# A change to a kernel

A Trainium2 kernel in raw Bass. Each change is traced through the code before it is run; then its result is given, and at the end why.

## The inputs

From the reference program:

~~~python
kernel_name = 'mk_decoder_postln_d1_seqx_r4_81aeb2'
~~~

The reference program's inputs, by name, type and shape:

~~~text
x: float32 [8, 112, 256]
ctx_1024: float32 [8, 375, 256]
mask_1x1xSxS2_ik0: int32 [1, 1, 112, 375]
L0_attn_w_qkv: float32 [256, 3072]
L0_attn_w_out: float32 [1024, 256]
L0_attn_b_out: float32 [256]
L0_xattn_Wq: float32 [256, 256]
L0_xattn_bq: float32 [256]
L0_xattn_Wk: float32 [256, 256]
L0_xattn_bk: float32 [256]
L0_xattn_Wv: float32 [256, 256]
L0_xattn_bv: float32 [256]
L0_xattn_Wo: float32 [256, 256]
L0_xattn_bo: float32 [256]
L0_ffn_up: float32 [8, 512, 256]
L0_ffn_gate: float32 [8, 512, 256]
L0_ffn_down: float32 [8, 256, 512]
L0_ffn_router: float32 [8, 256]
L0_ffn_w_up_s: float32 [512, 256]
L0_ffn_w_gate_s: float32 [512, 256]
L0_ffn_w_down_s: float32 [256, 512]
~~~

## The kernel

This version passes the check below. Parts that the changes do not touch are left out, as marked.

~~~python
from contextlib import ExitStack
import concourse.bass as bass
from concourse import mybir
dt = mybir.dt
F32, F32R, BF16, I32, U32 = dt.float32, dt.float32r, dt.bfloat16, dt.int32, dt.uint32
ALU = mybir.AluOpType
ACT = mybir.ActivationFunctionType
AX = mybir.AxisListType
B, S, C = 8, 112, 256
KC = C // 128
H = 16
D1 = 64
INNER = H * D1
G1 = 4
S2 = 375
KT = 3
SK = S2 // KT
D2 = C // H
VP = 32
E, HID = 8, 512
HT = HID // 128
T = B * S
TILE = 128
ROUTED_TILES = (T - E) // TILE + E
EPS = 1e-5
MASKED = 1e30
STRIPS = 4
GROUPS = H // STRIPS
SLOTS = B * GROUPS
RING = 2 * STRIPS
FEWEST_TILES = -(-T // TILE)
EXTRA_TILES = ROUTED_TILES - FEWEST_TILES
PAIRS = B // 2
NT = T // TILE
S_PAIR = 2 * S
WARM = 3
def build(nc, a, out):
    ctx = ExitStack()
    with ctx:
        def sb(name, shape, d=F32):
            return ctx.enter_context(nc.sbuf_tensor(name, shape, d))
        def sem(name):
            return ctx.enter_context(nc.semaphore(name))
        def sems(name, n):
            return [sem(f"{name}_{j}") for j in range(n)]
        bank = [ctx.enter_context(nc.psum_tensor(f"bank{j}", [128, 512], F32)) for j in range(8)]
        slots_x = nc.dram_tensor("slots_x", (ROUTED_TILES * TILE, C), F32, kind="Internal").ap()
        slots_s = nc.dram_tensor("slots_s", (ROUTED_TILES * TILE, C + 1), F32, kind="Internal").ap()
        ident = sb("ident", [128, 128])
        minus_half = sb("minus_half", [128, 1])
        xres = sb("xres", [128, NT, C])
        x2T = sb("x2T", [128, KC, T])
        wx = sb("wx", [128, 4, KC, C])
        cols = sb("cols", [128, 2, KC])
        rows = sb("rows", [128, 3, C])
        ybuf = sb("ybuf", [128, 2, C])
        stats = sb("stats", [128, 2, 6])
# ... lines 58 to 63 left out
        dns = sb("dns", [128, HT, C])
        blank = sb("blank", [128, C + 1])
        ids = sb("ids", [128, 2], U32)
        UG, DN = KC * 2 * HID, HT * C
        ARENA = E * (UG + DN)
        arena = sb("arena", [128, ARENA])
        top = [0]
        def carve(n):
            top[0] += n
            assert top[0] <= ARENA
            return arena[:, top[0] - n:top[0]]
# ... lines 75 to 77 left out
        v1 = [carve(INNER)[0:S] for _ in range(2)]
        qT = [carve(8 * S_PAIR).rearrange("p (k n) -> p k n", k=8) for _ in range(2)]
        kT = [carve(8 * S_PAIR).rearrange("p (k n) -> p k n", k=8) for _ in range(2)]
        oT1 = carve(8 * T).rearrange("p (k n) -> p k n", k=8)
        by_expert = arena[:, :].rearrange("p (e n) -> p e n", e=E)
        ug = by_expert[:, :, 0:UG].rearrange("p e (k n) -> p e k n", k=KC)
        dn = by_expert[:, :, UG:UG + DN].rearrange("p e (k n) -> p e k n", k=HT)
        nm1 = sb("nm1", [S, H])
        rs1 = sb("rs1", [S, H])
        rc1 = sb("rc1", [S, H])
        mid = sb("mid", [128, 1, 2 * KC * S2])
        ctxT = mid[:, 0, :].rearrange("p (b k n) -> p b k n", b=2, k=KC)
        kT2 = sb("kT2", [128, 2, KC, S2])
        qz = sb("qz", [128, 2, KC, 2, 2, S])
        v2_all = sb("v2", [128, 2 * KT * H * VP])
        v2 = v2_all[0:SK, :].rearrange("p (b k h d) -> p b k h d", b=2, k=KT, h=H)
        qscale = sb("qscale", [128, 2, S_PAIR])
        parity = sb("parity", [128, 2])
        x1T = sb("x1T", [128, KC, T])
        p2_all = sb("p2", [128, RING * S2])
        p2 = [p2_all[0:S, j * S2:(j + 1) * S2] for j in range(RING)]
        pT_all = sb("pT2", [128, RING * KT * S])
        pT2 = pT_all[:, :].rearrange("p (r t n) -> p r t n", r=RING, t=KT)
        nm2 = nm1[0:S, :]
        oT2 = sb("oT2", [128, 4, S])
        o2 = sb("o2", [S, C])
        rc2 = rc1[0:S, :]
        on2T = x1T
        mask_i = sb("mask_i", [S, S2], I32)
        mask0 = sb("mask0", [S, S2])
        allm = sb("allm", [S, 1])
        anym = sb("anym", [S, 1])
        anyw = oT2[0:S, :, :].rearrange("p k n -> p (k n)")[:, 0:128]
        bias = mask0
        p1 = [p2_all[0:S, j * G1 * S:(j + 1) * G1 * S].rearrange("p (k n) -> p k n", k=G1) for j in range(4)]
        pT1 = [pT_all[0:S, j * G1 * S:(j + 1) * G1 * S].rearrange("p (k n) -> p k n", k=G1) for j in range(4)]
        SH = 4 * TILE
# ... lines 115 to 143 left out
        hrT = spent[:, 2 * C:2 * C + HID].rearrange("p (k n) -> p k n", k=HT)
        gr = p2_all[:, 2 * C:2 * C + HID]
        zr = p2_all[:, 0:C]
        shared_r = p2_all[:, 4 * C:5 * C + 1]
        fin = [p2_all[:, j * C:(j + 1) * C] for j in (6, 7)]
        ysh = v2_all[:, 0:NT * (C + 1)].rearrange("p (b n) -> p b n", b=NT)
        mv3 = used[:, 640:642]
        st3 = used[:, 704:710]
# ... lines 152 to 159 left out
        zeroed = sem("zeroed")
        qk_pe, qk_sb, v1_pe, v1_sb = sem("qk_pe"), sem("qk_sb"), sem("v1_pe"), sem("v1_sb")
        scores1 = sems("scores1", 4)
        max1, norm1, turn1, pt1 = sem("max1"), sem("norm1"), sem("turn1"), sem("pt1")
        exp1 = sems("exp1", 4)
        rcp1 = sem("rcp1")
        pv1 = sems("pv1", 2)
        ot1 = sems("ot1", 2)
        wout1 = sem("wout1")
        xb1 = sem("xb1")
        y1, st1, ag1, ve1, rstd1, x1_done = (sem(n) for n in ("y1", "st1", "ag1", "ve1", "rstd1", "x1_done"))
        ctx_loaded = sems("ctx_loaded", 2)
        prep = sem("prep")
        q_any = sem("q_any")
        v2_ones = sem("v2_ones")
        xb2 = sem("xb2")
        x1t_pe, x1t_sb, q_pe, q_sb = (sem(n) for n in ("x1t_pe", "x1t_sb", "q_pe", "q_sb"))
        k_pe, k_sb, v_pe, v_sb = sem("k_pe"), sem("k_sb"), sem("v_pe"), sem("v_sb")
        scores2, max2, exp2, turn2 = sem("scores2"), sem("max2"), sem("exp2"), sem("turn2")
        pt2_act, pt2_dve = sem("pt2_act"), sem("pt2_dve")
        pv2 = sem("pv2")
        ot2 = sem("ot2")
        on_pe, rc_done, on_sb, ont_pe, ont_sb = (sem(n) for n in ("on_pe", "rc_done", "on_sb", "ont_pe", "ont_sb"))
        wo_pe = sem("wo_pe")
        y2, st2, ag2, ve2, rstd2, x2_done = (sem(n) for n in ("y2", "st2", "ag2", "ve2", "rstd2", "x2_done"))
        x2t_pe, x2t_sb = sem("x2t_pe"), sem("x2t_sb")
        lgt_sb = sem("lgt_sb")
        s_logit, s_route, s_incl, s_eload = sem("s_logit"), sem("s_route"), sem("s_incl"), sem("s_eload")
        sh_gu, sh_g, sh_h, sh_y, sh_ysb = (sem(n) for n in ("sh_gu", "sh_g", "sh_h", "sh_y", "sh_ysb"))
        scattered, tokens, shared_out = sem("scattered"), sem("tokens"), sem("shared_out")
        xs_loaded, shared_in = sem("xs_loaded"), sem("shared_in")
        xst_pe, xst_sb, gu_pe, g_sb, h_sb, ht_pe, ht_sb, yr_pe = (
            sem(n) for n in ("xst_pe", "xst_sb", "gu_pe", "g_sb", "h_sb", "ht_pe", "ht_sb", "yr_pe"))
        sum3, ids_sb, stats3, aggr3, ve3s, rstd3, done3, stored = (
            sem(n) for n in ("sum3", "ids_sb", "stats3", "aggr3", "ve3s", "rstd3", "done3", "stored"))
        PE_S1, PE_J1, PE_T1, PE_U1, PE_W1 = bank[0:2], bank[2:4], bank[4], bank[5:7], bank[7]
        PE_S2, PE_V2, PE_M2 = bank[0:STRIPS], bank[5], bank[6]
        PE_T2 = (bank[4], bank[7], PE_S2[0], PE_S2[1])
        PE_L2 = PE_S2[2]
        def head1(g, n):
            return 2 * G1 * (g // 2) + 2 * n + g % 2
        ROUTE_ONEHOT, ROUTE_SLOTS, ROUTE_EXPERTS = 4, 13 + NT, 19 + NT
        def routed_tiles(eng):
            eng.wait_ge(s_route, ROUTE_EXPERTS)
            return eng.value_load(extra_i[0:1, 0:1], min_val=0, max_val=EXTRA_TILES) + FEWEST_TILES
        def width(grp):
            return min(SH, T - grp * SH)
        block = ctx.enter_context(nc.Block())
        @block.sync
        def _(sp):
# ... lines 210 to 218 left out
            for j, n in enumerate(("b_out", "bv", "bo")):
                sp.dma_start(rows[:, j, :], a[n].to_broadcast([128, C])).then_inc(w_loaded["small"], 16)
            sp.dma_start(mask_i[:], a["mask"]).then_inc(w_loaded["mask"], 16)
            sp.dma_start(cols[:, 0, :], a["bq"]).then_inc(w_loaded["small"], 16)
            sp.dma_start(cols[:, 1, :], a["bk"]).then_inc(w_loaded["small"], 16)
            sp.dma_start(routerT[:], a["router"]).then_inc(w_loaded["small"], 16)
            for j, n in enumerate(("wq", "wk", "wv", "wo")):
                sp.dma_start(wx[:, j], a[n]).then_inc(w_loaded["small"], 16)
            for p in range(2):
                sp.dma_start(ctxT[:, p], a["ctxT"][p]).then_inc(ctx_loaded[p], 16)
            sp.dma_start(ugs[:], a["ug"][E]).then_inc(w_loaded["shared"], 16)
            sp.dma_start(dns[:], a["dn"][E]).then_inc(w_loaded["shared"], 16)
            sp.wait_ge(consts, 3)
            for t in range(ROUTED_TILES):
                sp.dma_start(slots_x[t * TILE:(t + 1) * TILE, :], blank[:, 0:C]).then_inc(zeroed, 16)
            for t in range(ROUTED_TILES):
                sp.dma_start(slots_s[t * TILE:(t + 1) * TILE, :], blank[:]).then_inc(zeroed, 16)
            def load_ctx(b):
                sp.wait_ge(v_pe, (b - 2) * KT + KT)
                sp.dma_start(ctxT[:, b % 2], a["ctxT"][b]).then_inc(ctx_loaded[b % 2], 16)
            load_ctx(2)
            sp.wait_ge(wout1, NT)
# ... lines 241 to 245 left out
            def load_tile(t):
                sp.dma_start(xs, slots_x[bass.ds(t * TILE, TILE), :]).then_inc(xs_loaded, 16)
            def load_shared(t):
                sp.dma_start(shared_r, slots_s[bass.ds(t * TILE, TILE), :]).then_inc(shared_in, 16)
# ... lines 250 to 267 left out
            sp.wait_ge(stored, tiles * 16)
            sp.sem_inc(pause, 1)
        @block.gpsimd
        def _(g):
            g.memset(ident[:], 0.0).then_inc(consts, 1)
            g.memset(minus_half[:], -0.5).then_inc(consts, 1)
            g.memset(blank[:, 0:C], 0.0)
            g.iota(blank[:, C:C + 1], pattern=[[0, 1]], base=1 << 20, channel_multiplier=1,
                   allow_small_or_imprecise_dtypes=True).then_inc(consts, 1)
            g.wait_ge(consts, 3)
            g.affine_select(out=ident[:], in_=ident[:], compare_op=ALU.not_equal, fill=1.0, base=0,
                            pattern=[[-1, 128]], channel_multiplier=1).then_inc(consts, 1)
            g.wait_ge(consts, 4)
            g.memset(ones[:], 1.0).then_inc(consts, 1)
            g.memset(v2_all[:], 0.0).then_inc(v2_ones, 1)
            g.wait_ge(v2_ones, 1)
            g.memset(v2[:, :, :, :, D2:D2 + 1], 1.0).then_inc(v2_ones, 1)
            g.wait_ge(consts, 5)
            g.iota(steps7[:], pattern=[[TILE, 7]], base=0, channel_multiplier=0,
                   allow_small_or_imprecise_dtypes=True).then_inc(consts, 1)
            g.iota(eidx[:], pattern=[[1, E]], base=0, channel_multiplier=0,
                   allow_small_or_imprecise_dtypes=True).then_inc(consts, 1)
            g.iota(tiles_i[:], pattern=[[1, ROUTED_TILES]], base=0, channel_multiplier=0,
                   allow_small_or_imprecise_dtypes=True).then_inc(consts, 1)
            g.wait_ge(w_loaded["x"], 16)
            g.wait_ge(w_loaded["small"], 16 * 10)
            def root(p, done):
                g.tensor_tensor(rstd[:, p:p + 1], veps[:, p:p + 1], minus_half[:], ALU.pow).then_inc(done, 1)
            for t in range(NT):
                if t >= 2:
                    g.wait_ge(y1, t - 1)
                g.tensor_tensor(xb[:, t % 2], xres[:, t], rows[:, 0], ALU.add).then_inc(xb1, 1)
                if t >= 1:
                    g.wait_ge(ve1, t)
# ... lines 302 to 304 left out
            def add_bo(t):
                g.wait_ge(x1_done, t + 1)
                if t < 2:
                    g.wait_ge(y1, NT)
                else:
                    g.wait_ge(y2, t - 1)
                g.tensor_tensor(xb[:, t % 2], xres[:, t], rows[:, 2], ALU.add).then_inc(xb2, 1)
            add_bo(0)
            add_bo(1)
# ... lines 314 to 327 left out
            g.iota(ysh[:, :, C:C + 1], pattern=[[TILE, NT]], base=0, channel_multiplier=1,
                   allow_small_or_imprecise_dtypes=True).then_inc(tokens, 1)
            g.wait_ge(tokens, 1)
            for b in range(NT):
# ... lines 332 to 335 left out
            def root3(t, p):
                g.wait_ge(ve3s, t + 1)
                g.tensor_tensor(rs3[:, p:p + 1], ve3[:, p:p + 1], minus_half[:], ALU.pow).then_inc(rstd3, 1)
            def to_out(t, p):
                g.wait_ge(done3, t + 1)
                g.sem_inc(pause, 1)
                g.indirect_dma_start(flat, bass.IndirectOffsetOnAxis(ids[:, p:p + 1], 0), fin[p], None,
                                     bounds_check=T - 1, oob_is_err=False).then_inc(stored, 16)
# ... lines 344 to 349 left out
        def _(pe):
            def project_qk(n):
                i, u = n // 8, n % 8
                if i == 0:
                    if n == 0:
                        pe.wait_ge(xT_loaded[0], 16)
                    if n > 0:
                        pe.wait_ge(w_qk[u], 16)
                elif n == 8:
                    pe.wait_ge(xT_loaded[1], 16)
                if n in (8, 9) or n >= 8 and u in (4, 5) or n >= 16 and u in (0, 1):
                    pe.wait_ge(v1_sb, 2 * (n // 4) - 2 + n % 2 + 1)
                elif n >= 2:
                    pe.wait_ge(qk_sb, n - 1)
                J = PE_J1[n % 2]
                for m in range(2):
                    if n == 0:
                        pe.wait_ge((w_first, w_qk[0])[m], 16)
                    for k in range(KC):
                        mm = pe.matmul(J[:, m * S_PAIR:(m + 1) * S_PAIR], wqk[:, 2 * u + m, k, :], xT[:, i, k, :],
                                       start=(k == 0), stop=(k == KC - 1))
                mm.then_inc(qk_pe, 1)
# ... lines 372 to 400 left out
            def turn(g, b):
                if b == 0:
                    pe.wait_ge(consts, 4)
                pe.wait_ge(norm1, b * 4 + (g + 1))
                if b * 4 + g >= 1:
                    pe.wait_ge(pt1, b * 4 + g)
                for n in range(G1):
                    mm = pe.transpose(PE_T1[0:S, n * S:(n + 1) * S], p1[g][:, n, :], ident[0:S, 0:S])
                mm.then_inc(turn1, 1)
            def value1(pair, b):
# ... lines 411 to 415 left out
                for n in range(G1):
                    for g in (2 * pair, 2 * pair + 1):
                        h = head1(g, n)
                        col = (h // 2 % 4) * S
                        mm = pe.matmul(PE_U1[pair][64 * (h % 2):64 * (h % 2) + 64, col:col + S],
                                       v1[b % 2][:, h * D1:(h + 1) * D1], pT1[g][:, n, :], start=True, stop=True)
                mm.then_inc(pv1[pair], 1)
            def out1(t):
                pe.wait_ge(ot1[1], t + 2)
                pe.wait_ge(ot1[0], t + 2)
                if t == 0:
                    pe.wait_ge(w_loaded["out"], 16)
                    pe.wait_ge(prep, 7)
                else:
                    pe.wait_ge(y1, t)
                for k in range(8):
                    mm = pe.matmul(PE_W1[:, 0:C], oT1[:, k, t * TILE:(t + 1) * TILE], wout[:, k, :], start=(k == 0), stop=(k == 7))
                mm.then_inc(wout1, 1)
            def turn_x1(t, M=PE_M2):
                pe.wait_ge(x1_done, t + 1)
                for k in range(KC):
                    mm = pe.transpose(M[:, k * TILE:(k + 1) * TILE], xres[:, t, k * 128:(k + 1) * 128], ident[:])
                mm.then_inc(x1t_pe, 1)
            def project_q(i, M=PE_M2):
                pe.wait_ge(x1t_sb, 5 if i == 1 else min(-(-(i + 1) * S_PAIR // TILE), NT))
                for m in range(KC):
                    for k in range(KC):
                        mm = pe.matmul(M[:, m * S_PAIR:(m + 1) * S_PAIR], wx[:, 0, k, m * 128:(m + 1) * 128],
                                       x1T[:, k, i * S_PAIR:(i + 1) * S_PAIR], start=(k == 0), stop=(k == KC - 1))
                mm.then_inc(q_pe, 1)
            def project_k(m, b, M=PE_M2):
                if m == 0:
                    pe.wait_ge(ctx_loaded[b % 2], (b // 2 + 1) * 16)
                for k in range(KC):
                    mm = pe.matmul(M[:, 0:S2], wx[:, 1, k, m * 128:(m + 1) * 128], ctxT[:, b % 2, k, :],
                                   start=(k == 0), stop=(k == KC - 1))
                mm.then_inc(k_pe, 1)
            def project_v(t, b, M=PE_M2):
                for k in range(KC):
                    mm = pe.matmul(M[0:SK, 0:C], ctxT[:, b % 2, k, t * SK:(t + 1) * SK], wx[:, 2, k, :],
                                   start=(k == 0), stop=(k == KC - 1))
                mm.then_inc(v_pe, 1)
            def between1(b, c):
                J = PE_J1[c % 2]
                if b < B - 1 and c < 2:
                    project_v1(b + 1, c)
                elif b < B - 2:
                    project_qk(8 + 4 * b + c - 2)
                elif b == B - 2:
                    if c == 2:
                        pe.wait_ge(w_loaded["small"], 16 * 10)
                    if c < 4:
                        pe.wait_ge(v1_sb, 2 * B - 3 + c)
                        project_k(c - 2, 0, J)
                    else:
                        pe.wait_ge(k_sb, c - 3)
                        project_v(c - 4, 0, J)
                elif c < 2:
                    pe.wait_ge(v_sb, c + 1)
                    turn_x1(c, J)
                elif c == 2:
                    pe.wait_ge(x1t_sb, 1)
                    project_v(2, 0, J)
                elif c == 3:
                    project_q(0, J)
                elif c == 4:
                    pe.wait_ge(v_sb, KT)
                    project_k(0, 1, J)
                else:
                    pe.wait_ge(q_sb, 1)
                    project_k(1, 1, J)
            pe.wait_ge(consts, 3)
            for _ in range(WARM):
                pe.matmul(PE_M2[:, 0:C], blank[:, 0:128], blank[:, 0:C], start=True, stop=True)
            for n in range(8):
                project_qk(n)
            for c in range(2):
                project_v1(0, c)
            for b in range(B):
                score1(0, b)
                if b >= 2:
                    out1(b - 2)
                between1(b, 0)
                if b < 2:
                    between1(b, 1)
                score1(1, b)
                if b >= 2:
                    between1(b, 1)
                turn(0, b)
# ... lines 505 to 513 left out
                if b == 1:
                    pe.wait_ge(prep, 5)
                    pe.matmul(PE_W1[:, 0:S], anyw, ident[0:S, 0:S], start=True, stop=True).then_inc(q_any, 1)
            def score2(n):
                b, g = n // GROUPS, n % GROUPS
# ... lines 519 to 523 left out
                else:
                    pe.wait_ge(max2, n * STRIPS)
                if g == 0:
                    pe.wait_ge(q_sb, b // 2 + 1)
                    pe.wait_ge(k_sb, (b + 1) * KC)
                m, par = g // 2, g % 2
                for r in range(STRIPS):
                    rows_r = slice(32 * r, 32 * r + 32)
                    mm = pe.matmul(PE_S2[r][0:S, 0:S2], qz[rows_r, b // 2 % 2, m, par, b % 2, :], kT2[rows_r, b % 2, m, :],
                                   start=True, stop=True)
                mm.then_inc(scores2, 1)
            def turn2_(n, r):
                pe.wait_ge(exp2, n * STRIPS + r + 1)
                if n == 0 and r == 0:
                    pe.wait_ge(pt1, 4 * B)
                elif n == 0 and r == 1:
                    pe.wait_ge(y1, NT)
                elif r == 0:
                    pe.wait_ge(pt2_act, n * 3 - 2)
                elif r == 1:
                    pe.wait_ge(pt2_act, n * 3 - 1)
                elif n + 1 < SLOTS:
                    pe.wait_ge(max2, (n + 1) * STRIPS + r - 1)
                i = n * STRIPS + r
                for t in range(KT):
                    mm = pe.transpose(PE_T2[r][0:SK, t * S:(t + 1) * S], p2[i % RING][:, t * SK:(t + 1) * SK], ident[0:S, 0:S])
                mm.then_inc(turn2, 1)
            def value2(n):
                b, g = n // GROUPS, n % GROUPS
                pe.wait_ge(pt2_act, n * 3 + 3)
                pe.wait_ge(pt2_dve, n + 1)
                if g == 0:
                    pe.wait_ge(v_sb, b * KT + KT)
                    if b == 0:
                        pe.wait_ge(ot1[0], B)
                    else:
                        pe.wait_ge(ot2, b)
                for t in range(KT):
                    for r in range(STRIPS):
                        mm = pe.matmul(PE_V2[VP * r:VP * r + VP, g * S:(g + 1) * S], v2[:, b % 2, t, g * STRIPS + r, :],
                                       pT2[0:SK, (n * STRIPS + r) % RING, t, :], start=(t == 0), stop=(t == KT - 1))
                mm.then_inc(pv2, 1)
            def turn_o(b, M=PE_M2):
                pe.wait_ge(ot2, b + 1)
                for n in range(4):
                    mm = pe.transpose(M[0:S, n * 128:(n + 1) * 128], oT2[:, n, :], ident[:])
                mm.then_inc(on_pe, 1)
            def turn_on(b, M=PE_M2):
                pe.wait_ge(on_sb, b + 1)
                for k in range(KC):
                    mm = pe.transpose(M[:, k * S:(k + 1) * S], o2[:, k * 128:(k + 1) * 128], ident[0:S, 0:S])
                mm.then_inc(ont_pe, 1)
            def out2(t):
                pe.wait_ge(ont_sb, t + 2)
                for k in range(KC):
                    mm = pe.matmul(PE_M2[:, 0:C], on2T[:, k, t * TILE:(t + 1) * TILE], wx[:, 3, k, :], start=(k == 0), stop=(k == KC - 1))
                mm.then_inc(wo_pe, 1)
            def turn_x2(t, M=PE_L2):
                pe.wait_ge(x2_done, t + 1)
                for k in range(KC):
                    mm = pe.transpose(M[:, k * TILE:(k + 1) * TILE], xres[:, t, k * 128:(k + 1) * 128], ident[:])
                mm.then_inc(x2t_pe, 1)
            def between_first(g, place):
# ... lines 587 to 604 left out
            def between(n, place):
                b, g = n // GROUPS, n % GROUPS
                if place == 1:
                    pe.wait_ge(max2, n * STRIPS + 3)
                if b == 0:
                    between_first(g, place)
# ... lines 611 to 644 left out
            def lent_banks_back(n):
                b, g = n // GROUPS, n % GROUPS
                if n >= 2:
                    pe.wait_ge(pt2_act, (n - 1) * 3)
                    pe.wait_ge(pt2_dve, n - 1)
                if g == 1 and b >= 1:
                    pe.wait_ge(v_sb, b * KT + KT)
                if g == 2 and b >= 3:
                    pe.wait_ge(x2t_sb, b - 2)
                if g == 3 and b + 1 < B:
                    pe.wait_ge(v_sb, (b + 1) * KT + 1)
                if g == 0 and b >= 1:
                    pe.wait_ge(v_sb, b * KT + 2)
            for n in range(SLOTS):
                score2(n)
# ... lines 660 to 676 left out
            def logits_first():
                pe.wait_ge(x2t_sb, NT - 1)
                for k in range(KC):
                    for j in range(STRIPS):
                        n = len(range(j, NT - 1, STRIPS))
                        tokens = x2T[:, k, :].rearrange("p (t n) -> p t n", n=TILE)[:, j:NT - 1:STRIPS, :]
                        mm = pe.matmul(bank[0][32 * j:32 * j + 32, 0:n * TILE].rearrange("p (t n) -> p t n", n=TILE), routerT[:, k, :], tokens,
                                       start=(k == 0), stop=(k == KC - 1))
                mm.then_inc(s_logit, 1)
            def logits_rest():
                pe.wait_ge(x2t_sb, NT)
                j = (NT - 1) % STRIPS
                for k in range(KC):
                    mm = pe.matmul(bank[7][32 * j:32 * j + 32, 0:TILE], routerT[:, k, :], x2T[:, k, (NT - 1) * TILE:T],
                                   start=(k == 0), stop=(k == KC - 1))
                mm.then_inc(s_logit, 1)
            def turn_logits(half):
                pe.wait_ge(lgt_sb, half + 1)
                n = 32 * min(STRIPS, NT - half * STRIPS)
                mm = pe.transpose(bank[6][:, half * 128:half * 128 + n], lgT[0:n, half * TILE:(half + 1) * TILE], ident[0:n, 0:n])
                if half:
                    mm.then_inc(s_logit, 1)
            def shared(n, part, ks=range(KC)):
                if part == 0 and n >= 2 and ks[0] == 0:
                    pe.wait_ge(sh_h, n - 1)
                grp, m = n // HT, n % HT
                for k in ks:
                    mm = pe.matmul(bank[2 + 2 * (n % 2) + part][:, 0:width(grp)], ugs[:, k, part * HID + m * 128:part * HID + (m + 1) * 128],
                                   x2T[:, k, grp * SH:grp * SH + width(grp)], start=(k == 0), stop=(k == KC - 1))
                if k == KC - 1:
                    mm.then_inc(sh_gu, 1)
            def shared_down(grp):
                pe.wait_ge(sh_h, (grp + 1) * HT)
                for n in range(width(grp) // TILE):
                    t = grp * 4 + n
                    if t >= 2:
                        pe.wait_ge(sh_ysb, t - 1)
                    for m in range(HT):
                        mm = pe.matmul(bank[6 + t % 2][:, 0:C], hTs[:, m, n * TILE:(n + 1) * TILE], dns[:, m, :],
                                       start=(m == 0), stop=(m == HT - 1))
                    mm.then_inc(sh_y, 1)
# ... lines 718 to 739 left out
            pe.matmul(bank[1][:, NT * E:2 * NT * E], ones[:], onehot.rearrange("p b e -> p (b e)"),
                      start=True, stop=True).then_inc(s_incl, 1)
            shared(2, 1, range(1, 2))
            for n in (3, 4):
# ... lines 744 to 750 left out
            XB, GB, UB, HB, YB = bank[0], bank[2], bank[4], bank[1], bank[6]
            def head_tile(t, first):
                pe.wait_ge(xs_loaded, t * 16 + 16)
                if not first:
                    pe.wait_ge(xst_sb, t)
                for k in range(KC):
                    mm = pe.transpose(XB[:, k * 128:(k + 1) * 128], xs[:, k * 128:(k + 1) * 128], ident[:])
                mm.then_inc(xst_pe, 1)
            def gate(t, e, first):
                pe.wait_ge(xst_sb, t + 1)
                if not first:
                    pe.wait_ge(g_sb, t)
                for k in range(KC):
                    mm = pe.matmul(GB[:, :], xsT[:, k, :], arena[:, bass.ds(e[k], HID)], start=(k == 0), stop=(k == KC - 1))
                mm.then_inc(gu_pe, 1)
            def up(t, e):
                for k in range(KC):
                    mm = pe.matmul(UB[:, :], xsT[:, k, :], arena[:, bass.ds(e[KC + k], HID)], start=(k == 0), stop=(k == KC - 1))
                mm.then_inc(gu_pe, 1)
            def turn_h(t, first):
                pe.wait_ge(h_sb, t + 1)
                if not first:
                    pe.wait_ge(ht_sb, t)
                for m in range(HT):
                    mm = pe.transpose(HB[:, m * 128:(m + 1) * 128], hr[:, m * 128:(m + 1) * 128], ident[:])
                mm.then_inc(ht_pe, 1)
            def down(t, e, first):
                pe.wait_ge(ht_sb, t + 1)
                if first:
                    pe.wait_ge(sh_ysb, NT)
                else:
                    pe.wait_ge(sum3, t)
                for m in range(HT):
                    mm = pe.matmul(YB[:, 0:C], hrT[:, m, :], arena[:, bass.ds(e[m], C)], start=(m == 0), stop=(m == HT - 1))
                mm.then_inc(yr_pe, 1)
            def of_expert(t, offsets):
                e = pe.value_load(expert[0:1, bass.ds(t, 1)], min_val=0, max_val=E - 1)
                return [pe.snap(e * (UG + DN) + o) for o in offsets]
            def gates_ups(t):
                return of_expert(t, [part * HID + k * 2 * HID for part in range(2) for k in range(KC)])
            def downs(t):
                return of_expert(t, [UG + m * C for m in range(HT)])
            head_tile(0, True)
            e = gates_ups(0)
            shared(7, 0)
            shared(7, 1)
            pe.wait_ge(w_experts, 32 * E)
            pe.wait_ge(sh_h, 7)
            gate(0, e, True)
            shared_down(1)
            up(0, e)
            head_tile(1, False)
            def step(t, first, last):
                e = gates_ups(t + 1)
                gate(t + 1, e, False)
                d = downs(t)
                turn_h(t, first)
                up(t + 1, e)
                if not last:
                    head_tile(t + 2, False)
                down(t, d, first)
            step(0, True, False)
            with pe.Fori(1, tiles - 2) as t:
                step(t, False, False)
            step(tiles - 2, False, True)
            d = downs(tiles - 1)
            turn_h(tiles - 1, False)
            down(tiles - 1, d, False)
        @block.scalar
        def _(act):
            def evac_v(c, b):
                act.wait_ge(v1_pe, 2 * b + c + 1)
                if b >= 2:
                    act.wait_ge(pv1[1], b - 1)
                act.activation(v1[b % 2][:, 512 * c:512 * (c + 1)], PE_J1[c][0:S, :], ACT.Copy).then_inc(v1_sb, 1)
            def exps(g, b):
                act.wait_ge(max1, b * 4 + (g + 1))
                if b >= 1:
                    act.wait_ge(turn1, b * 4 + (g - 3))
                for n in range(G1):
                    h = G1 * g + n
                    e = act.activation(p1[g][:, n, :], PE_S1[g % 2][0:S, n * S:(n + 1) * S], ACT.Exp,
                                       bias=nm1[:, h:h + 1], accum_out=rs1[:, h:h + 1])
                e.then_inc(exp1[g], 1)
            def evac_o(half, b):
                act.wait_ge(pv1[half], b + 1)
                act.activation(oT1[:, 4 * half:4 * half + 4, b * S:(b + 1) * S],
                               PE_U1[half][:, 0:4 * S].rearrange("p (k n) -> p k n", k=4), ACT.Copy).then_inc(ot1[half], 1)
            def evac_k(m, b, J=PE_M2):
                act.wait_ge(k_pe, b * KC + (m + 1))
                act.activation(kT2[:, b % 2, m, :], J[:, 0:S2], ACT.Identity, bias=cols[:, 1, m:m + 1]).then_inc(k_sb, 1)
            def evac_x1(t, M=PE_M2):
                act.wait_ge(x1t_pe, t + 1)
                act.activation(x1T[:, :, t * TILE:(t + 1) * TILE], M[:, 0:KC * TILE].rearrange("p (k n) -> p k n", k=KC),
                               ACT.Copy).then_inc(x1t_sb, 1)
            def evac_on(b):
                act.wait_ge(ont_pe, b + 1)
                act.activation(on2T[:, :, b * S:(b + 1) * S], PE_M2[:, 0:KC * S].rearrange("p (k n) -> p k n", k=KC),
                               ACT.Copy).then_inc(ont_sb, 1)
            def evac_x2(t, M=PE_L2):
                act.wait_ge(x2t_pe, t + 1)
                act.activation(x2T[:, :, t * TILE:(t + 1) * TILE], M[:, 0:KC * TILE].rearrange("p (k n) -> p k n", k=KC),
                               ACT.Copy).then_inc(x2t_sb, 1)
# ... lines 854 to 871 left out
                        evac_k(m, 0, PE_J1[m])
                evac_o(0, b)
                if b == B - 1:
                    evac_k(0, 1, PE_J1[0])
                    evac_k(1, 1, PE_J1[1])
                evac_o(1, b)
            def exps2(n, r):
                i = n * STRIPS + r
                act.wait_ge(max2, i + 1)
                act.activation(p2[i % RING], p2[i % RING], ACT.Exp, bias=nm2[:, i % H:i % H + 1], scale=-1.0).then_inc(exp2, 1)
            def evac_pt(n, r):
                i = n * STRIPS + r
                act.wait_ge(turn2, i + 1)
                if n >= 2:
                    act.wait_ge(pv2, n - 1)
                act.activation(pT2[0:SK, i % RING], PE_T2[r][0:SK, 0:KT * S].rearrange("p (k n) -> p k n", k=KT),
                               ACT.Copy).then_inc(pt2_act, 1)
            def before_exps(n):
                b, g = n // GROUPS, n % GROUPS
                if b == 0 and g >= 2:
                    evac_x1(g + 2)
                if g == 1 and 1 <= b < B - 1:
                    evac_k(0, b + 1)
            def between(n, place):
                b, g = n // GROUPS, n % GROUPS
                if (g, place) == (0, 1) and b == 0:
                    evac_x1(2)
                if (g, place) == (1, 0) and b == 0:
                    evac_x1(3)
                if (g, place) == (1, 0) and 1 <= b < B - 1:
                    evac_k(1, b + 1)
# ... lines 903 to 926 left out
            def evac_logits():
                act.wait_ge(s_logit, 1)
                act.activation(lgT[:, 0:TILE], bank[0][:, 0:TILE], ACT.Copy)
                n = 32 * ((NT - 1) % STRIPS)
                act.activation(lgT[0:n, TILE:2 * TILE], bank[0][0:n, TILE:2 * TILE], ACT.Copy).then_inc(lgt_sb, 1)
            def shared_silu(n):
                act.wait_ge(sh_gu, 2 * n + 1)
                if n >= 1:
                    act.wait_ge(sh_h, n)
                act.activation(gs[:, 0:width(n // HT)], bank[2 + 2 * (n % 2)][:, 0:width(n // HT)], ACT.Silu).then_inc(sh_g, 1)
            evac_logits()
            evac_on(B - 1)
            shared_silu(0)
            evac_x2(NT - 1, bank[1])
            for n in range(1, 2 * HT):
                shared_silu(n)
            def tile_silu(t, first):
                act.wait_ge(gu_pe, t * 2 + 1)
                if not first:
                    act.wait_ge(h_sb, t)
                act.activation(gr[:], bank[2][:], ACT.Silu).then_inc(g_sb, 1)
            def evac_h(t, first):
                act.wait_ge(ht_pe, t + 1)
                if not first:
                    act.wait_ge(yr_pe, t)
                act.activation(hrT, bank[1][:].rearrange("p (k n) -> p k n", k=HT), ACT.Copy).then_inc(ht_sb, 1)
            tiles = routed_tiles(act)
            tile_silu(0, True)
# ... lines 955 to 961 left out
        def _(v):
            def evac_qk(n):
                i, u = n // 8, n % 8
                v.wait_ge(qk_pe, n + 1)
                if i >= 2:
                    v.wait_ge(scores1[3], 2 * i - 2)
                dst = (qT if u < 4 else kT)[i % 2][:, 2 * (u % 4):2 * (u % 4) + 2, :]
                v.tensor_scalar(dst, PE_J1[n % 2][:, 0:2 * S_PAIR].rearrange("p (k n) -> p k n", k=2),
                                D1 ** -0.5 if u < 4 else 1.0, None, ALU.mult).then_inc(qk_sb, 1)
            def rowmax(g, b):
                v.wait_ge(scores1[g], b + 1)
                if b >= 1:
                    v.wait_ge(exp1[g], b)
                v.tensor_reduce(nm1[:, G1 * g:G1 * g + G1], PE_S1[g % 2][0:S, 0:G1 * S].rearrange("p (k n) -> p k n", k=G1),
                                AX.X, ALU.max, negate=True).then_inc(max1, 1)
            def normalise(g, b):
                c = slice(G1 * g, G1 * g + G1)
                v.wait_ge(exp1[g], b + 1)
                v.reciprocal(rc1[:, c], rs1[:, c]).then_inc(rcp1, 1)
                v.wait_ge(rcp1, b * 4 + (g + 1))
                v.tensor_tensor(p1[g], p1[g], rc1[:, c].unsqueeze(2).to_broadcast([S, G1, S]), ALU.mult).then_inc(norm1, 1)
            def evac_pt(g, b):
                v.wait_ge(turn1, b * 4 + (g + 1))
                if b >= 1:
                    v.wait_ge(pv1[g // 2], b)
                v.tensor_copy(pT1[g], PE_T1[0:S, 0:G1 * S].rearrange("p (k n) -> p k n", k=G1)).then_inc(pt1, 1)
            def layernorm_a(src, done, added, b, p, sy, ss, sa, sv):
                v.wait_ge(done, b + 1)
                v.wait_ge(added, b + 1)
                v.tensor_tensor(ybuf[:, p], src, xb[:, p], ALU.add).then_inc(sy, 1)
                v.wait_ge(sy, b + 1)
                v.bn_stats(stats[:, p], ybuf[:, p]).then_inc(ss, 1)
                v.wait_ge(ss, b + 1)
                v.sem_inc(pause, 1)
                v.bn_aggr(mv[:, p], stats[:, p]).then_inc(sa, 1)
                v.wait_ge(sa, b + 1)
                v.tensor_scalar(veps[:, p:p + 1], mv[:, p, 1:2], EPS, None, ALU.add).then_inc(sv, 1)
            def ln1_a(t):
                layernorm_a(PE_W1[:, 0:C], wout1, xb1, t, t % 2, y1, st1, ag1, ve1)
            def ln1_b(t):
                p = t % 2
                v.wait_ge(rstd1, t + 1)
                v.tensor_scalar(xres[:, t], ybuf[:, p], mv[:, p, 0:1], rstd[:, p:p + 1], ALU.subtract, ALU.mult).then_inc(x1_done, 1)
            def mask_bias():
                v.wait_ge(w_loaded["mask"], 16)
                v.tensor_scalar(mask0[:], mask_i[:], 0.0, None, ALU.is_equal).then_inc(prep, 1)
                v.wait_ge(prep, 1)
                v.tensor_reduce(allm[:], mask0[:], AX.X, ALU.min).then_inc(prep, 1)
                v.wait_ge(prep, 2)
                v.tensor_scalar(anym[:], allm[:], -1.0, 1.0, ALU.mult, ALU.add).then_inc(prep, 1)
                v.wait_ge(prep, 3)
                v.wait_ge(consts, 5)
                v.tensor_scalar(anyw, ones[0:S, :], anym[:], None, ALU.mult).then_inc(prep, 1)
                v.tensor_scalar(bias[:], mask0[:], anym[:], MASKED, ALU.mult, ALU.mult).then_inc(prep, 1)
            def query_scale():
                v.wait_ge(q_any, 1)
                v.wait_ge(consts, 4)
                v.tensor_reduce(parity[:], ident[:].rearrange("p (a two d) -> p two a d", two=2, d=D2), AX.XY, ALU.add).then_inc(prep, 1)
                v.wait_ge(prep, 6)
                for par in range(2):
                    last = v.tensor_scalar(qscale[:, par].rearrange("p (j n) -> p j n", j=2),
                                           PE_W1[:, 0:S].unsqueeze(1).to_broadcast([128, 2, S]),
                                           parity[:, par:par + 1], -D2 ** -0.5, ALU.mult, ALU.mult)
                last.then_inc(prep, 1)
            def evac_q(i, M=PE_M2):
                v.wait_ge(q_pe, i + 1)
                if i == 0:
                    v.wait_ge(prep, 7)
                if i >= 2:
                    v.wait_ge(scores2, (2 * i - 2) * GROUPS)
                for m in range(KC):
                    last = v.scalar_tensor_tensor(out=qz[:, i % 2, m].rearrange("p a j n -> p a (j n)"),
                                                  in0=M[:, m * S_PAIR:(m + 1) * S_PAIR].unsqueeze(1).to_broadcast([128, 2, S_PAIR]),
                                                  scalar=cols[:, 0, m:m + 1], in1=qscale[:], op0=ALU.add, op1=ALU.mult)
                last.then_inc(q_sb, 1)
            def evac_v(t, b, M=PE_M2):
                v.wait_ge(v_pe, b * KT + (t + 1))
                v.tensor_tensor(v2[:, b % 2, t, :, 0:D2], M[0:SK, 0:C].rearrange("p (h d) -> p h d", h=H),
                                rows[0:SK, 1, :].rearrange("p (h d) -> p h d", h=H), ALU.add).then_inc(v_sb, 1)
            for n in range(8):
                evac_qk(n)
            for b in range(B):
                rowmax(0, b)
                rowmax(1, b)
                normalise(0, b)
                if b >= 2:
                    ln1_a(b - 2)
                rowmax(2, b)
                normalise(1, b)
                if b == B - 1:
                    evac_pt(0, b)
                rowmax(3, b)
                if b < B - 1:
                    evac_pt(0, b)
# ... lines 1056 to 1081 left out
                if b == 1:
                    query_scale()
            def mask_and_max(n, r):
                i = n * STRIPS + r
                v.wait_ge(scores2, n + 1)
                if i >= RING:
                    v.wait_ge(turn2, i - RING + 1)
                v.sem_inc(pause, 1)
                v.tensor_tensor_reduce(p2[i % RING], PE_S2[r][0:S, 0:S2], bias[:], 1.0, 3e38, ALU.add, ALU.min,
                                       accum_out=nm2[:, i % H:i % H + 1]).then_inc(max2, 1)
            def evac_pt2(n):
                i = n * STRIPS + STRIPS - 1
                v.wait_ge(turn2, i + 1)
                if n >= 2:
                    v.wait_ge(pv2, n - 1)
                v.tensor_copy(pT2[0:SK, i % RING], PE_T2[STRIPS - 1][0:SK, 0:KT * S].rearrange("p (k n) -> p k n", k=KT)).then_inc(pt2_dve, 1)
            def evac_ot(b):
                v.wait_ge(pv2, GROUPS * (b + 1))
                if b >= 1:
                    v.wait_ge(on_pe, b)
                v.tensor_copy(oT2[:], PE_V2[:, 0:4 * S].rearrange("p (k n) -> p k n", k=4)).then_inc(ot2, 1)
            def normalise2(b, M=PE_M2):
                o = M[0:S, :].rearrange("p (h d) -> p h d", h=H)
                v.wait_ge(on_pe, b + 1)
                v.reciprocal(rc2[:].unsqueeze(2), o[:, :, D2:D2 + 1]).then_inc(rc_done, 1)
                v.wait_ge(rc_done, b + 1)
                v.tensor_tensor(o2[:].rearrange("p (h d) -> p h d", h=H), o[:, :, 0:D2],
                                rc2[:].unsqueeze(2).to_broadcast([S, H, D2]), ALU.mult).then_inc(on_sb, 1)
            def ln2_a(t):
                layernorm_a(PE_M2[:, 0:C], wo_pe, xb2, t, t % 2, y2, st2, ag2, ve2)
            def ln2_b(t):
                p = t % 2
                v.wait_ge(rstd2, t + 1)
                v.tensor_scalar(xres[:, t], ybuf[:, p], mv[:, p, 0:1], rstd[:, p:p + 1], ALU.subtract, ALU.mult).then_inc(x2_done, 1)
# ... lines 1116 to 1158 left out
            def shared_product(k):
                v.wait_ge(sh_g, k + 1)
                v.wait_ge(sh_gu, 2 * k + 2)
                v.tensor_tensor(hTs[:, k % HT, 0:width(k // HT)], gs[:, 0:width(k // HT)], bank[3 + 2 * (k % 2)][:, 0:width(k // HT)], ALU.mult).then_inc(sh_h, 1)
            n = [0]
            def chain(ins):
                n[0] += 1
                ins.then_inc(s_route, 1)
                v.wait_ge(s_route, n[0])
            shared_product(0)
            v.wait_ge(s_logit, 2)
            rest = slice(32 * ((NT - 1) % STRIPS), 32 * ((NT - 1) % STRIPS) + 32)
            v.tensor_copy(lgT[rest, TILE:2 * TILE], bank[7][rest, 0:TILE]).then_inc(lgt_sb, 1)
            v.wait_ge(s_logit, 3)
            chain(v.tensor_copy(logit, bank[6][:, 0:NT * 32].rearrange("p (b e) -> p b e", b=NT)[:, :, 0:E]))
# ... lines 1174 to 1194 left out
            for e in range(E):
                if e == 0:
                    v.tensor_copy(ends[:, 1:2], ntile[:, 0:1]).then_inc(s_eload, 1)
                else:
                    v.wait_ge(s_eload, e)
                    v.tensor_tensor(ends[:, e + 1:e + 2], ends[:, e:e + 1], ntile[:, e:e + 1], ALU.add).then_inc(s_eload, 1)
            v.wait_ge(s_eload, E)
            shared_product(3)
# ... lines 1203 to 1217 left out
            def shared_sum(b):
                v.wait_ge(sh_y, b + 1)
                v.tensor_tensor(ysh[:, b, 0:C], bank[6 + b % 2][:, 0:C], xres[:, b], ALU.add).then_inc(sh_ysb, 1)
            v.wait_ge(x2_done, NT)
            for b in range(4):
                shared_sum(b)
            for k in range(4, 7):
                if k == 4:
                    v.wait_ge(sh_y, 4)
                shared_product(k)
            def evac_x(t, first):
                v.wait_ge(xst_pe, t + 1)
                if not first:
                    v.wait_ge(gu_pe, t * 2)
                v.tensor_copy(xsT, bank[0][:, 0:KC * 128].rearrange("p (k n) -> p k n", k=KC)).then_inc(xst_sb, 1)
            def product(t, first):
                v.wait_ge(g_sb, t + 1)
                v.wait_ge(gu_pe, t * 2 + 2)
                if not first:
                    v.wait_ge(ht_pe, t)
                v.tensor_tensor(hr[:], gr[:], bank[4][:], ALU.mult).then_inc(h_sb, 1)
            def finish(t, first, p=0):
                v.wait_ge(yr_pe, t + 1)
                v.wait_ge(shared_in, t * 16 + 16)
                if not first:
                    v.wait_ge(done3, t)
                v.tensor_tensor(zr, bank[6][:, 0:C], shared_r[:, 0:C], ALU.add).then_inc(sum3, 1)
                if not first and p == 0:
                    v.wait_ge(stored, t * 16)
# ... lines 1247 to 1252 left out
                v.wait_ge(aggr3, t + 1)
                v.tensor_scalar(ve3[:, p:p + 1], mv3[:, 1:2], EPS, None, ALU.add).then_inc(ve3s, 1)
                v.wait_ge(rstd3, t + 1)
                v.tensor_scalar(fin[p], zr, mv3[:, 0:1], rs3[:, p:p + 1], ALU.subtract, ALU.mult).then_inc(done3, 1)
# ... lines 1257 to 1273 left out
def kernel(**inputs):
# ... lines 1275 to 1278 left out
    def tiles(w):
        return np.ascontiguousarray(w.reshape(-1, 128, w.shape[1]).transpose(1, 0, 2))
    def split(w, n):
        return np.ascontiguousarray(w.reshape(KC, 128, n, -1).transpose(1, 2, 0, 3))
    def per_batch(x):
        return np.ascontiguousarray(x.transpose(0, 2, 1).reshape(B, KC, 128, -1).transpose(0, 2, 1, 3))
    def by_group(w, axis):
        split = w.shape[:axis] + (2, STRIPS, 2, D2) + w.shape[axis + 1:]
        return np.ascontiguousarray(np.swapaxes(w.reshape(split), axis + 1, axis + 2).reshape(w.shape))
# ... lines 1288 to 1312 left out
    aps = {n: nc.dram_tensor("in_" + n, v.shape, dt.from_np(v.dtype), kind="ExternalInput").ap() for n, v in arrays.items()}
    out = nc.dram_tensor("out_x", (B, S, C), F32, kind="ExternalOutput").ap()
# ... lines 1315 to 1318 left out
~~~

## The check

Each version is built for the chip and then run in the instruction-level simulator with its race detector on. The run must end, and the outputs must be finite and agree with the reference within bounds. A version can fail by a data race, a semaphore race, a deadlock, NaN or inf, wrong values, a read of memory that it has not written, or a refusal by the build. The simulator fills memory that was never written with NaN and refuses most reads of bytes that still belong to an earlier tile.

## Change 1, to the kernel above

~~~diff
--- before.py
+++ after.py
@@ -14,7 +14,8 @@
 G1 = 4
 S2 = 375
 KT = 3
-SK = S2 // KT
+SP = S2 + S2 % 2
+KEYS = [(128 * t, min(128 * t + 128, S2)) for t in range(KT)]
 D2 = C // H
 VP = 32
 E, HID = 8, 512
@@ -33,7 +34,6 @@
 PAIRS = B // 2
 NT = T // TILE
 S_PAIR = 2 * S
-WARM = 3
 def build(nc, a, out):
     ctx = ExitStack()
     with ctx:
@@ -90,12 +90,13 @@
         kT2 = sb("kT2", [128, 2, KC, S2])
         qz = sb("qz", [128, 2, KC, 2, 2, S])
         v2_all = sb("v2", [128, 2 * KT * H * VP])
-        v2 = v2_all[0:SK, :].rearrange("p (b k h d) -> p b k h d", b=2, k=KT, h=H)
+        v2 = v2_all[:, :].rearrange("p (b k h d) -> p b k h d", b=2, k=KT, h=H)
         qscale = sb("qscale", [128, 2, S_PAIR])
         parity = sb("parity", [128, 2])
         x1T = sb("x1T", [128, KC, T])
-        p2_all = sb("p2", [128, RING * S2])
-        p2 = [p2_all[0:S, j * S2:(j + 1) * S2] for j in range(RING)]
+        p2_all = sb("p2", [128, RING * SP])
+        p2_rows = p2_all[0:S, :].rearrange("p (r n) -> p r n", r=RING)
+        p2 = [p2_rows[:, j, 0:S2] for j in range(RING)]
         pT_all = sb("pT2", [128, RING * KT * S])
         pT2 = pT_all[:, :].rearrange("p (r t n) -> p r t n", r=RING, t=KT)
         nm2 = nm1[0:S, :]
@@ -172,6 +173,7 @@
         prep = sem("prep")
         q_any = sem("q_any")
         v2_ones = sem("v2_ones")
+        p2_padded = sem("p2_padded")
         xb2 = sem("xb2")
         x1t_pe, x1t_sb, q_pe, q_sb = (sem(n) for n in ("x1t_pe", "x1t_sb", "q_pe", "q_sb"))
         k_pe, k_sb, v_pe, v_sb = sem("k_pe"), sem("k_sb"), sem("v_pe"), sem("v_sb")
@@ -280,6 +282,7 @@
             g.wait_ge(consts, 4)
             g.memset(ones[:], 1.0).then_inc(consts, 1)
             g.memset(v2_all[:], 0.0).then_inc(v2_ones, 1)
+            g.memset(p2_rows[:, :, S2:SP], 0.0).then_inc(p2_padded, 1)
             g.wait_ge(v2_ones, 1)
             g.memset(v2[:, :, :, :, D2:D2 + 1], 1.0).then_inc(v2_ones, 1)
             g.wait_ge(consts, 5)
@@ -451,8 +454,9 @@
                                    start=(k == 0), stop=(k == KC - 1))
                 mm.then_inc(k_pe, 1)
             def project_v(t, b, M=PE_M2):
+                k0, k1 = KEYS[t]
                 for k in range(KC):
-                    mm = pe.matmul(M[0:SK, 0:C], ctxT[:, b % 2, k, t * SK:(t + 1) * SK], wx[:, 2, k, :],
+                    mm = pe.matmul(M[0:k1 - k0, 0:C], ctxT[:, b % 2, k, k0:k1], wx[:, 2, k, :],
                                    start=(k == 0), stop=(k == KC - 1))
                 mm.then_inc(v_pe, 1)
             def between1(b, c):
@@ -485,8 +489,8 @@
                     pe.wait_ge(q_sb, 1)
                     project_k(1, 1, J)
             pe.wait_ge(consts, 3)
-            for _ in range(WARM):
-                pe.matmul(PE_M2[:, 0:C], blank[:, 0:128], blank[:, 0:C], start=True, stop=True)
+            for j, first in ((4, 128), (7, 80), (0, 128), (1, 80)):
+                pe.matmul(bank[j][:, first:first + C], blank[:, 0:128], blank[:, 0:C], start=True, stop=True)
             for n in range(8):
                 project_qk(n)
             for c in range(2):
@@ -546,7 +550,8 @@
                     pe.wait_ge(max2, (n + 1) * STRIPS + r - 1)
                 i = n * STRIPS + r
                 for t in range(KT):
-                    mm = pe.transpose(PE_T2[r][0:SK, t * S:(t + 1) * S], p2[i % RING][:, t * SK:(t + 1) * SK], ident[0:S, 0:S])
+                    k0, k1 = KEYS[t][0], min(KEYS[t][0] + 128, SP)
+                    mm = pe.transpose(PE_T2[r][0:k1 - k0, t * S:(t + 1) * S], p2_rows[:, i % RING, k0:k1], ident[0:S, 0:S])
                 mm.then_inc(turn2, 1)
             def value2(n):
                 b, g = n // GROUPS, n % GROUPS
@@ -559,9 +564,10 @@
                     else:
                         pe.wait_ge(ot2, b)
                 for t in range(KT):
+                    n_keys = KEYS[t][1] - KEYS[t][0]
                     for r in range(STRIPS):
-                        mm = pe.matmul(PE_V2[VP * r:VP * r + VP, g * S:(g + 1) * S], v2[:, b % 2, t, g * STRIPS + r, :],
-                                       pT2[0:SK, (n * STRIPS + r) % RING, t, :], start=(t == 0), stop=(t == KT - 1))
+                        mm = pe.matmul(PE_V2[VP * r:VP * r + VP, g * S:(g + 1) * S], v2[0:n_keys, b % 2, t, g * STRIPS + r, :],
+                                       pT2[0:n_keys, (n * STRIPS + r) % RING, t, :], start=(t == 0), stop=(t == KT - 1))
                 mm.then_inc(pv2, 1)
             def turn_o(b, M=PE_M2):
                 pe.wait_ge(ot2, b + 1)
@@ -824,6 +830,8 @@
                     act.wait_ge(pv1[1], b - 1)
                 act.activation(v1[b % 2][:, 512 * c:512 * (c + 1)], PE_J1[c][0:S, :], ACT.Copy).then_inc(v1_sb, 1)
             def exps(g, b):
+                if (g, b) == (0, 0):
+                    act.wait_ge(p2_padded, 1)
                 act.wait_ge(max1, b * 4 + (g + 1))
                 if b >= 1:
                     act.wait_ge(turn1, b * 4 + (g - 3))
@@ -884,7 +892,7 @@
                 act.wait_ge(turn2, i + 1)
                 if n >= 2:
                     act.wait_ge(pv2, n - 1)
-                act.activation(pT2[0:SK, i % RING], PE_T2[r][0:SK, 0:KT * S].rearrange("p (k n) -> p k n", k=KT),
+                act.activation(pT2[:, i % RING], PE_T2[r][:, 0:KT * S].rearrange("p (k n) -> p k n", k=KT),
                                ACT.Copy).then_inc(pt2_act, 1)
             def before_exps(n):
                 b, g = n // GROUPS, n % GROUPS
@@ -1035,9 +1043,10 @@
                                                   scalar=cols[:, 0, m:m + 1], in1=qscale[:], op0=ALU.add, op1=ALU.mult)
                 last.then_inc(q_sb, 1)
             def evac_v(t, b, M=PE_M2):
+                n_keys = KEYS[t][1] - KEYS[t][0]
                 v.wait_ge(v_pe, b * KT + (t + 1))
-                v.tensor_tensor(v2[:, b % 2, t, :, 0:D2], M[0:SK, 0:C].rearrange("p (h d) -> p h d", h=H),
-                                rows[0:SK, 1, :].rearrange("p (h d) -> p h d", h=H), ALU.add).then_inc(v_sb, 1)
+                v.tensor_tensor(v2[0:n_keys, b % 2, t, :, 0:D2], M[0:n_keys, 0:C].rearrange("p (h d) -> p h d", h=H),
+                                rows[0:n_keys, 1, :].rearrange("p (h d) -> p h d", h=H), ALU.add).then_inc(v_sb, 1)
             for n in range(8):
                 evac_qk(n)
             for b in range(B):
@@ -1094,7 +1103,7 @@
                 v.wait_ge(turn2, i + 1)
                 if n >= 2:
                     v.wait_ge(pv2, n - 1)
-                v.tensor_copy(pT2[0:SK, i % RING], PE_T2[STRIPS - 1][0:SK, 0:KT * S].rearrange("p (k n) -> p k n", k=KT)).then_inc(pt2_dve, 1)
+                v.tensor_copy(pT2[:, i % RING], PE_T2[STRIPS - 1][:, 0:KT * S].rearrange("p (k n) -> p k n", k=KT)).then_inc(pt2_dve, 1)
             def evac_ot(b):
                 v.wait_ge(pv2, GROUPS * (b + 1))
                 if b >= 1:
~~~

### Trace

1. The hunks in order.
- Constants: `SK` (125) goes; `SP` = 376 and `KEYS` = (0,128), (128,256), (256,375) come.
- `WARM` goes.
- `v2` takes all 128 partitions. `p2_all` grows from 8*375 to 8*376 columns, and slot j moves to column 376j, with one pad column at 376j+375.
- New semaphore `p2_padded`; a gpsimd memset of the pad columns.
- `project_v` uses `KEYS`, so 128, 128 and 119 output rows.
- The warm matmuls go to banks 4, 7, 0, 1 at columns 128, 80, 128, 80 instead of bank 6.
- `turn2_` transposes 128, 128 and 120 columns of `p2_rows`.
- `value2` contracts over 128, 128, 119 partitions.
- `exps(0, 0)` waits for `p2_padded`.
- ACT's and DVE's evacuations of `PE_T2` into `pT2` take 128 rows; `evac_v` takes n_keys rows.

2. Coverage of the keys. Widths 128+128+119 = 375 = S2. `project_v` for t=2 reads `ctxT[..., 256:375]`, the last element of a 375-wide row, so it stays in bounds. It writes `M[0:119, 0:256]`, and `evac_v` reads `M[0:119, 0:C]` with `rows[0:119, 1, :]`, where `rows` is loaded by a broadcast over 128 partitions. For t=0 and 1 all are 128 rows. The three blocks match in writer and reader, and the split of keys agrees with the transposes below, which start at 0, 128, 256.

3. Which bytes does `value2` read? For t=2, `v2[0:119, ...]` and `pT2[0:119, ...]`. Columns 0..15 of each head come from `evac_v`, column 16 from the ones memset, the rest up to 32 from `g.memset(v2_all[:], 0.0)`, all 128 partitions. The ones memset now reaches row 127 because `v2` does; it still waits `v2_ones` 1. The softmax denominator is summed over 128+128+119 keys with ones, so it counts exactly 375. The consumer's wait on `v2_ones` is in left-out lines; the semaphore's count remains 2 because the new memset increments `p2_padded`.

4. `turn2_` for t=2: k0=256, k1=min(384, 376)=376, so the stationary operand is `p2_rows[:, j, 256:376]`, 112 partitions by 120 columns, and the output is `PE_T2[r][0:120, 224:336]`. Column 375 of the slot is the pad. Is it always written? The memset writes rows 0:112 of columns 375, 751, ..., 3007. `p1` occupies columns 0:1792, so pads 375, 751, 1127, 1503 are later overwritten by attention-1 probabilities, which are finite. Pads 1879 and up stay zero until `turn2_` has read them. The pad comes out as row 119 of the transpose, a row which `value2` for t=2 (0:119) does not read. Whatever finite number it holds is harmless, and the transpose puts it only in its own output row.

5. Is the pad memset ordered with its neighbours? ACT's first write to `p1` is `exps(0, 0)`, behind `act.wait_ge(p2_padded, 1)`; later exps follow on ACT's queue. DVE's `normalise` waits `exp1`. PE's `turn2_` waits `exp2`, incremented by ACT after that same wait. DVE's `mask_and_max` writes only 0:375 of each slot, `p2_rows[:, j, 0:S2]`, so it misses every pad; slot 0 ends at 375 and slot 1 starts at 376. Against `p1` its writes wait `scores2`, which PE issues after the attention-1 transposes. No unordered pair appears.

6. Can that wait hang? Gpsimd reaches the memset after `consts` 4, whose increments are its own. ACT waits for 1 and exactly one increment exists. Closed.

7. Rows 120:128 of the evacuation. `evac_pt` reads `PE_T2[r][:, 0:336]`, all 128 partitions, while t=2 writes only rows 0:120 of columns 224:336. Who wrote rows 120:128 there? `PE_T2` is banks 4, 7, 0, 1. The warm matmuls have 128 stationary columns, so they write all partitions: bank 4 columns 128:384, bank 7 80:336, bank 0 128:384, bank 1 80:336. Each contains 224:336. Values are 0 from `blank[:, 0:C]`, which is memset before `consts` 3 is reached.

8. Do later writers break those rows? `score1` banks and `PE_T1` use rows 0:S in the printed lines; `out1` writes bank 7 columns 0:256 with all rows, finite. Lent banks also receive matmul results. All are PE writes, and the Trainium skill's TensorE page states that matmuls start and complete in program order, so `turn2` at its count covers the warm writes too. The stale rows land in `pT2` rows 120..127 of t=2, never contracted.

9. Accumulate flags: does a nonzero or set `has_written` from a warm matmul reach a result? Each printed group that follows starts with `start=(k == 0)`, `start=(t == 0)`, `start=(m == 0)` or `start=True`, which the PSUM page describes as clearing the bits. Closed. Bank 6 loses its warm write: `normalise2` reads `M[0:S, :]`, which `turn_o` fills with 4*128 = 512 columns; attention-1's bank 6 is filled by `value1` as two 64-row halves over 448 columns. No reader needed the warm zeros.

10. Bank conflicts: rows 125 to 127 lie in the quadrant 96-127 that was already touched, so the taller accesses add no same-bank-and-quadrant pair. Waits kept: `pt2_act`, `pt2_dve` and `max2` guard reuse of `PE_T2`. In `pT2`, the added rows are written and reused under the same `pv2` waits, and `pT1` uses rows 0:112.

11. Operand rules. Outputs 120x112 fp32 reach column 336 of 512, within a bank. `value2` output partitions 32r are unchanged; K = 128 or 119 starts at partition 0. ACT and DVE read PSUM in fp32. The gpsimd memset is in SBUF. `v2[0:n_keys, ...]` has partition step one row. Legal.

12. Other views of `p2_all`: `gr` 512:1024, `zr` 0:256, `shared_r` 1024:1281, `fin` 1536:2048, all below 3008. Slots shift by at most 7 columns. ACT writes `gr` after all its `evac_pt` waits. Waits of the loads are partly left out, and no printed line ties one to a single slot.

13. Space. Printed tensors per partition come to about 209,080 bytes with the new 12,032 for `p2` (98,304 in the arena), against about 208 KiB. The left-out tensors must share about 3.9 KiB, including `xb` of 2,048, so the exact total cannot be formed. Growth is 8*4 = 32 bytes. One more semaphore brings the printed ones to about 100, under the 256 on the core, of which some are reserved.

14. Weighing. No fault survived. The riskiest new access is the 128-row read of `PE_T2` over rows 120:128, closed by `pe.matmul(bank[j][:, first:first + C], ...)` for j = 4, 7, 0, 1; next is the pad column, closed by the memset and ACT's wait. What remains is 32 bytes of SBUF and left-out uses of the changed names. The forecast is a pass.

Verdict before the run: it passes the check (chance of passing: 91 in 100).

### Result

The version passed the check. It also gave the right result on a Trainium2 chip.

## Why change 1 passed

A near version read memory that it had not written, or went out of bounds:

~~~text
RuntimeError: Attempt to read data for psum tensor bank4 (id: 5) accessed memory that's partially uninitialized
~~~

From that version to this one:

~~~diff
--- before.py
+++ after.py
@@ -35,5 +35,4 @@
 NT = T // TILE
 S_PAIR = 2 * S
-WARM = 3
 def build(nc, a, out):
     ctx = ExitStack()
@@ -175,4 +174,5 @@
         q_any = sem("q_any")
         v2_ones = sem("v2_ones")
+        p2_padded = sem("p2_padded")
         xb2 = sem("xb2")
         x1t_pe, x1t_sb, q_pe, q_sb = (sem(n) for n in ("x1t_pe", "x1t_sb", "q_pe", "q_sb"))
@@ -283,4 +283,5 @@
             g.memset(ones[:], 1.0).then_inc(consts, 1)
             g.memset(v2_all[:], 0.0).then_inc(v2_ones, 1)
+            g.memset(p2_rows[:, :, S2:SP], 0.0).then_inc(p2_padded, 1)
             g.wait_ge(v2_ones, 1)
             g.memset(v2[:, :, :, :, D2:D2 + 1], 1.0).then_inc(v2_ones, 1)
@@ -489,6 +490,6 @@
                     project_k(1, 1, J)
             pe.wait_ge(consts, 3)
-            for _ in range(WARM):
-                pe.matmul(PE_M2[:, 0:C], blank[:, 0:128], blank[:, 0:C], start=True, stop=True)
+            for j, first in ((4, 128), (7, 80), (0, 128), (1, 80)):
+                pe.matmul(bank[j][:, first:first + C], blank[:, 0:128], blank[:, 0:C], start=True, stop=True)
             for n in range(8):
                 project_qk(n)
@@ -830,4 +831,6 @@
                 act.activation(v1[b % 2][:, 512 * c:512 * (c + 1)], PE_J1[c][0:S, :], ACT.Copy).then_inc(v1_sb, 1)
             def exps(g, b):
+                if (g, b) == (0, 0):
+                    act.wait_ge(p2_padded, 1)
                 act.wait_ge(max1, b * 4 + (g + 1))
                 if b >= 1:
~~~

The riskiest place is the full-height read `PE_T2[r][:, 0:KT * S]`. For t=2 the transpose writes only `k1 - k0` = 376 - 256 = 120 rows at columns 224:336, so rows 120:128 there need another writer. The rule is the checker's, as the message shows: every byte that ACT's or DVE's evacuation reads must have been written, even if the result is never used.

The new matmuls `for j, first in ((4, 128), (7, 80), (0, 128), (1, 80))` use 128 columns of `blank` as the stationary operand. They write every partition of columns 128:384 or 80:336 in the four banks of `PE_T2`. Both ranges contain 224:336.

The near version sent its warm matmuls only to `PE_M2`, bank 6. Its message names `bank4`, which is `PE_T2[0]`; likely the first `evac_pt(0, 0)` of ACT met the unwritten rows, though the message names no instruction.

The memset of `p2_rows[:, :, S2:SP]` covers a second gap. Pads 375, 751, 1127 and 1503 lie inside the 1792 columns of `p1`, but 1879 and later do not, and `turn2_` reads them. `act.wait_ge(p2_padded, 1)` orders the memset before ACT's first write to `p1`.

`value2` contracts only 128, 128 and 119 rows, so the filler never enters a sum. The near version on a chip: not run.

The trace in hindsight. The forecast was right. Step 7 decided it: it found rows 120:128 of columns 224:336 unwritten by the transposes and matched them to the new matmuls, the gap in the near version's message.

Step 13 is false: "about 209,080 bytes". The printed SBUF tensors add up to 200,888 bytes per partition, with 12,032 for `p2` and 98,304 for the arena. Its "about 3.9 KiB" left for the rest is therefore wrong as well; about 212,800 - 200,888 leaves about 11,900 bytes.

Step 8 on banks 0 and 1 and on lent banks, and step 9 on bank 6, rested partly on left-out lines of `score1`, `between` and `value1`. The pass settles for the checker that the exact space fits and that the unseen uses of these banks do no harm; the correct chip run agrees.

To carry over. When an evacuation is widened to all partitions, compare its read rectangle with what each transpose writes, the shortest last block included, and find the writer of every leftover row in every bank used, and of every pad column read.
